# Transformer block with two attentions, routed experts and product-key experts

A Trainium2 kernel in raw Bass, and a series of changes to it. Each change is traced through the code, then its result is given.

The kernel keeps 32 tiles of 128 tokens in `x_all` and runs one instruction stream per engine, ordered against one another by counted semaphores. A first attention and the routing run in turns of 8 tiles; routed rows go through `slots` and `made` in DRAM, while four expert buffers in SBUF are loaded and reused; a second attention then runs in blocks of 4 tiles. In the last phase each turn takes two tiles: SP loads them into `xt[p]`, PE writes similarities, scores, hidden values and output sums into banks `4 * p` to `4 * p + 3`, ACT applies exponentials and Silu, and DVE picks the best key pairs that GpSimd and PE weigh and add. PSUM banks and `xt` buffers are reused every turn, and each reuse waits on a semaphore that shows the earlier reader is done.

## The inputs

The reference program's inputs, by name, type and shape:

~~~text
x: float32 [32, 128, 128]
ctx_1024: float32 [32, 77, 128]
L0_xattn_Wq: float32 [128, 128]
L0_xattn_bq: float32 [128]
L0_xattn_Wk: float32 [128, 128]
L0_xattn_bk: float32 [128]
L0_xattn_Wv: float32 [128, 128]
L0_xattn_bv: float32 [128]
L0_xattn_Wo: float32 [128, 128]
L0_xattn_bo: float32 [128]
L0_ffn_Wg: float32 [128, 16]
L0_ffn_w1: float32 [16, 128, 512]
L0_ffn_w2: float32 [16, 512, 128]
L1_ffn_W_up: float32 [512, 128]
L1_ffn_W_down: float32 [128, 512]
L1_ffn_W_q: float32 [512, 128]
L1_ffn_keys: float32 [4, 64, 2, 64]
L1_ffn_down_embed: float32 [512, 128]
L1_ffn_up_embed: float32 [512, 128]
~~~

## The kernel

This version passes the check below. Parts that the changes do not touch are left out, as marked.

~~~python
from contextlib import ExitStack
import numpy as np
import concourse.bass as bass
from concourse import mybir
F32 = mybir.dt.float32
BF16 = mybir.dt.bfloat16
U32 = mybir.dt.uint32
ALU = mybir.AluOpType
ACT = mybir.ActivationFunctionType
AXX = mybir.AxisListType.X
P = 128
D = 128
NT = 32
BT = 4
TT = 2 * BT
NB = NT // BT
NI = NB // 2
TK = 77
HEADS_A = 16
DH = D // HEADS_A
KJ = TK // HEADS_A
KA = KJ * HEADS_A
NE = 16
CAP = NT * P // NE
F = 512
FC = F // P
NBUF = 4
HP = 4
NK = 64
TOP = 8
PE_N = 512
XI = PE_N // NK
LATE = 4
SUMS = TOP + (TOP - 1) * LATE
DENSE = XI * NK
WIDE = DENSE + SUMS
ROOM = WIDE + SUMS
HD = 1
LAST_HEADS = (1, 2, 3, 0)
EPS = 1e-5
MASKED = -1e30
DUMP = NT * P
class Steps:
    def __init__(self, eng, sem):
        self.eng, self.sem, self.n = eng, sem, 0
    def turn(self):
        self.eng.sem_clear(self.sem)
        self.n = 0
    def mark(self, ins):
        ins.then_inc(self.sem, 1)
        self.n += 1
        return self.n
    def need(self, n):
        self.eng.wait_ge(self.sem, n)
    def __call__(self, ins):
        self.need(self.mark(ins))
def program(nc, a):
    with ExitStack() as ctx:
        def sb(name, shape, dt=F32):
            return ctx.enter_context(nc.sbuf_tensor(f"{name}_sb", shape, dt))
        def sem(name):
            return ctx.enter_context(nc.semaphore(name))
        bank = [ctx.enter_context(nc.psum_tensor(f"bank{n}", [P, 512], F32)) for n in range(8)]
        two = range(2)
        x_all = sb("x_all", [P, NT, D])
        ctx_nat = sb("ctx_nat", [TK, NT, D])
        ctx_t = sb("ctx_t", [P, NT, TK])
        ident = sb("ident", [P, P])
        head_mask = sb("head_mask", [P, KA])
        before = sb("before", [P, P], BF16)
        ones_bf = sb("ones_bf", [P, P], BF16)
        causal = sb("causal", [P, TK])
        expert_less = sb("expert_less", [P, NE])
        centre = sb("centre", [P, P])
        dump_row = sb("dump_row", [P, NT])
        minus_half = sb("minus_half", [P, TT])
        eps1 = sb("eps1", [P, 1])
        eps_d = sb("eps_d", [P, 1])
        arena = sb("arena", [P, 4, HP * ROOM])
        vv = [arena[:, p, :].rearrange("p (h w) -> p h w", h=HP) for p in two]
        pp = [arena[:, 2 + p, 0:HP * WIDE].rearrange("p (h w) -> p h w", h=HP) for p in two]
        zeros = arena[:, 2, 0:1024]
        he = [arena[:, 0, p * FC * CAP:(p + 1) * FC * CAP].rearrange("p (c s) -> p c s", c=FC) for p in two]
        xe = [arena[:, 1, b * CAP:(b + 1) * CAP].rearrange("p (s d) -> p s d", s=2) for b in range(NBUF)]
        xe_t = [arena[:, 1, (NBUF + p) * CAP:(NBUF + p + 1) * CAP] for p in two]
# ... lines 86 to 176 left out
        y_out = [sem(f"y_out{p}") for p in two]
        made_row_ready = sem("made_row_ready")
        gathered = [sem(f"gathered{n}") for n in range(NB)]
        cc_mm, cc_ready = sem("cc_mm"), sem("cc_ready")
        (x2_ready, cstat2_ready, crstd2_ready, cstat3_ready, crstd3_ready, cxnt_mm, cxnt_ready, csc_mm, cmax_ready, cbias_ready, cexp_ready, cpt_mm,
         cpt_ready, co_mm, x3_ready, croot3_ready) = map(sem, (
            "x2_ready cstat2_ready crstd2_ready cstat3_ready crstd3_ready cxnt_mm cxnt_ready csc_mm cmax_ready cbias_ready cexp_ready cpt_mm "
            "cpt_ready co_mm x3_ready croot3_ready").split())
        (down_mm, xt3_mm, xt3_ready, cxh_ready, sim_mm, sim_ready, score_mm, up_mm, h1_ready, near_ready, vv_ready,
         best_ready, own_ready, bexp_ready, norm_ready, pp_ready, picked_ready, weighed, silu_ready, tail_ready, wt_mm,
         out_mm, x4_ready) = map(sem, (
            "down_mm xt3_mm xt3_ready cxh_ready sim_mm sim_ready score_mm up_mm h1_ready near_ready vv_ready "
            "best_ready own_ready bexp_ready norm_ready pp_ready picked_ready weighed silu_ready tail_ready wt_mm "
            "out_mm x4_ready").split())
        xt_in = [sem(f"xt_in{p}") for p in two]
        wt_ready = [sem(f"wt_ready{p}") for p in two]
        def sims(p):
            return bank[4 * p + 1][:, :].rearrange("p (s h k) -> p s h k", s=2, h=HP)
        def top_y(p):
            return sims(p)[:, 0][:, :, 0:TOP]
        def most(p):
            return sims(p)[:, 0][:, :, TOP]
        stored = [sem(f"stored{p}") for p in two]
        ctx_row = ctx_t[:, :, :].rearrange("p n k -> p (n k)")
        pieces = [(lo, min(lo + 512, NT * TK)) for lo in range(0, NT * TK, 512)]
        block = ctx.enter_context(nc.Block())
        FIRST = 0
        def load_expert(eng, e, b):
            eng.dma_start(w1[b][:, :], a["w1"][bass.ds(e, 1), :, :].rearrange("o m f -> m (o f)")).then_inc(w_in[b], 16)
            eng.dma_start(w2[b][:, :, :], a["w2"][bass.ds(e, 1), :, :].rearrange("o (c f) m -> f (o c) m", c=FC)
                          ).then_inc(w_in[b], 16)
        x_rows = a["x"].rearrange("b t d -> t b d")
        out_rows = a["out"].rearrange("b t d -> t b d")
        def begin(eng, sems, by=1):
            for s in sems:
                eng.sem_inc(s, by)
        def hold(eng, s, value):
            eng.wait_ge(s, value)
            eng.sem_inc(held, 1)
        @block.sync
        def _(sp):
            begin(sp, (*x_in, *xe_in, *y_out, *xt_in), 16)
            def load_blocks(i):
                for p in two:
                    sp.wait_ge(x_in[p], 16 + 32 * i)
                    sp.dma_start(x_all[:, bass.ds(i * TT + p * BT, BT), :],
                                 x_rows[:, bass.ds(i * TT + p * BT, BT), :]).then_inc(x_in[p], 16)
                    sp.dma_start(ctx_t[:, bass.ds(i * TT + p * BT, BT), :],
                                 a["ctx_t"][:, bass.ds(i * TT + p * BT, BT), :]).then_inc(x_in[p], 16)
            load_blocks(0)
            load_blocks(1)
            sp.dma_start(wq1[:, :, :], a["w_q"].rearrange("(c q) d -> q c d", q=P)).then_inc(wts_z, 16)
            sp.dma_start(keys1[:, :, :], a["keys"]).then_inc(wts_z, 16)
            for b in range(NBUF):
                load_expert(sp, b, b)
            sp.dma_start(ctx_nat[:, :, :], a["ctx"].rearrange("b k d -> k b d")).then_inc(ctx_in, 16)
            for t, src in ((w_up_t[:, :], a["w_up_t"]), (w_down_t[:, :, :], a["w_down_t"].rearrange("(c i) d -> i c d", c=FC)),
                           (down_t[:, :], a["down_t"]), (up_e[:, :, :], a["up_e"].rearrange("(c i) d -> i c d", c=FC))):
                sp.dma_start(t, src).then_inc(wts_d, 16)
            with sp.Fori(2, NI) as i:
                load_blocks(i)
            for n in two:
                for p in two:
                    sp.wait_ge(scattered[n][p], 16 * BT * (NI // 2))
            def load_slots(i, b):
                sp.wait_ge(xe_in[b], 16 + 16 * i)
                sp.dma_start(xe[b][:, :, :],
                             a["slots"][bass.ds(i * NBUF * CAP + b * CAP, CAP), :].rearrange("(s p) d -> p s d", p=P)
                             ).then_inc(xe_in[b], 16)
            def experts(i, more):
                for b in range(NBUF):
                    if more:
                        sp.wait_ge(xet_mm, 1 + NBUF * i + b + 1)
                        load_slots(i + 1, b)
                    sp.wait_ge(y_ready, 1 + NBUF * i + b + 1)
                    sp.dma_start(a["made"][bass.ds(i * NBUF * CAP + b * CAP, CAP), :].rearrange("(s p) d -> p s d", p=P),
                                 ye[b % 2][:, :, :]).then_inc(y_out[b % 2], 16)
                    if more:
                        load_expert(sp, i * NBUF + NBUF + b, b)
            for b in range(NBUF):
                load_slots(0, b)
            with sp.Fori(0, NE // NBUF - 1) as i:
                experts(i, True)
            experts(NE // NBUF - 1, False)
            def load_d(i):
                for p in two:
                    sp.wait_ge(up_mm, 1 + 2 * i)
                    sp.wait_ge(xt_in[p], 16 + 16 * i)
                    sp.dma_start(xt[p][:, :], x3_t[:, bass.ds(i * 2 + p, 1), :].rearrange("d o t -> d (o t)")
                                 ).then_inc(xt_in[p], 16)
            def store_d(i):
                for p in two:
                    sp.wait_ge(x4_ready, 1 + 2 * i + p + 1)
                    sp.dma_start(out_rows[:, bass.ds(i * 2 + p, 1), :],
                                 x_all[:, bass.ds(i * 2 + p, 1), :]).then_inc(stored[p], 16)
            sp.wait_ge(xt3_ready, 1)
            load_d(0)
            load_d(1)
            sp.wait_ge(xt3_ready, NB)
            with sp.Fori(2, NT // 2) as i:
                load_d(i)
                store_d(i - 2)
            store_d(NT // 2 - 2)
            store_d(NT // 2 - 1)
            for p in two:
                sp.wait_ge(stored[p], 16 * (NT // 2))
        @block.gpsimd
        def _(pool):
# ... lines 285 to 289 left out
            step(pool.memset(head_mask[:, :], 1.0))
            step(pool.affine_select(out=hm, in_=hm, compare_op=ALU.is_ge, fill=0.0, base=0,
                                    pattern=[[0, KJ], [-DH, HEADS_A]], channel_multiplier=1))
            step(pool.affine_select(out=hm, in_=hm, compare_op=ALU.is_ge, fill=0.0, base=DH - 1,
                                    pattern=[[0, KJ], [DH, HEADS_A]], channel_multiplier=-1))
            step(pool.memset(minus_half[:, :], -0.5))
# ... lines 296 to 310 left out
            def roots1(i):
# ... lines 312 to 316 left out
                step(pool.tensor_tensor(nb[:, :], mv[:, :, 0], rstd[:, :], ALU.mult))
                pool.tensor_scalar(nb[:, :], nb[:, :], -1.0, None, ALU.mult).then_inc(rstd1_ready, 1)
            def roots2(i):
                pool.wait_ge(stat2_ready, 2 * i + 2)
# ... lines 321 to 324 left out
                step(pool.tensor_tensor(nb2[:, :], mv2[:, :, 0], rstd2[:, :], ALU.mult))
                pool.tensor_scalar(nb2[:, :], nb2[:, :], -1.0, None, ALU.mult).then_inc(rstd2_ready, 1)
            def counts(i):
                pool.wait_ge(oh_ready, i + 1)
# ... lines 329 to 331 left out
                pool.wait_ge(loc_mm, i + 1)
                pool.tensor_tensor(carry[:, :], carry[:, :], oh_sums[:, 0, :], ALU.add).then_inc(carry_ready, 1)
            def rows(i):
                tiles = slice(i * TT, i * TT + TT)
# ... lines 336 to 371 left out
            def gathers(g):
                for n in range(g * BT, g * BT + BT):
                    pool.indirect_dma_start(out=made_x[:, n, :], out_offset=None, in_=a["made"],
                                            in_offset=bass.IndirectOffsetOnAxis(ap=made_row[:, n:n + 1], axis=0)
                                            ).then_inc(gathered[g], 16)
            def biases3(g):
# ... lines 378 to 381 left out
                step(pool.tensor_tensor(cnb[p][:, :], cmv3[p][:, :, 0], crstd[p][:, :], ALU.mult))
                pool.tensor_scalar(cnb[p][:, :], cnb[p][:, :], -1.0, None, ALU.mult).then_inc(crstd3_ready, 1)
            for p in two:
                pool.wait_ge(y_out[p], 16 + 16 * (NE // 2))
# ... lines 386 to 394 left out
            def sums(i, p):
                pool.wait_ge(near_ready, 2 * i + p + 1)
                pool.tensor_tensor(vv[p][:, 0:HP - 1, 0:DENSE].rearrange("p h (i j) -> p h i j", i=XI),
                                   near[p][:, 0:HP - 1, TOP:2 * TOP].unsqueeze(3).broadcast_to([P, HP - 1, XI, NK]),
                                   sim_y[p][:, :, :].unsqueeze(2).broadcast_to([P, HP - 1, XI, NK]),
                                   ALU.add).then_inc(vv_ready, 1)
            def weigh(i, p):
                pool.wait_ge(pp_ready, 2 * i + p + 1)
                pool.wait_ge(picked_ready, 1 + 2 * i + p + 1)
                pool.tensor_tensor(pp[p][:, :, :], pp[p][:, :, :], picked[p][:, :, :], ALU.mult).then_inc(weighed, 1)
            with pool.Fori(0, NT // 2 - 1) as i:
                sums(i, 0)
# ... lines 407 to 412 left out
            pool.wait_ge(pp_ready, NT)
            pool.wait_ge(picked_ready, 1 + NT)
            for h in LAST_HEADS:
                pool.tensor_tensor(pp[1][:, h, :], pp[1][:, h, :], picked[1][:, h, :], ALU.mult).then_inc(weighed, 1)
        @block.scalar
        def _(act):
# ... lines 419 to 427 left out
            def copy(done, dst, src):
                act.activation(dst, src, ACT.Copy).then_inc(done, 1)
            def normalise(first, dst, scale, bias, done):
                for t in range(BT):
                    ins = act.activation(dst[:, t, :], x_all[:, first + t, :], ACT.Identity,
                                         bias=bias[:, t:t + 1], scale=scale[:, t:t + 1])
                ins.then_inc(done, 1)
            def normalised(i, p):
                act.wait_ge(rstd1_ready, i + 1)
                if i:
                    act.wait_ge(xnt_mm, 2 * (i - 1) + p + 1)
                normalise(i * TT + p * BT, xn[p], rstd[:, p * BT:p * BT + BT], nb[:, p * BT:p * BT + BT], xn_ready)
            def tokens_out(i, p):
                act.wait_ge(xnt_mm, 2 * i + p + 1)
                if i:
                    act.wait_ge(sc_mm, 2 * (i - 1) + p + 1)
                copy(xnt_ready, xn_t[p][:, :, :], bank[2 + p][:, :].rearrange("p (b t) -> p b t", b=BT))
            def keys_out(i, p):
                act.wait_ge(g_mm, 2 * i + p + 1)
                if i:
                    act.wait_ge(sc_mm, 2 * (i - 1) + p + 1)
                copy(g_ready, gk[p][:, :, :], bank[p][:, 0:BT * KA].rearrange("p (b k) -> p b k", b=BT))
            def exps(i, p):
                act.wait_ge(shift_ready, 2 * i + p + 1)
                act.activation(attn[p][:, :, :], attn[p][:, :, :], ACT.Exp, scale=DH ** -0.5).then_inc(exp_ready, 1)
            def probabilities_out(i, p):
                act.wait_ge(at_mm, 2 * i + p + 1)
                if i:
                    act.wait_ge(o_mm, 2 * (i - 1) + p + 1)
                copy(at_ready, attn_t[p][:, :, :], bank[4 + p][0:KA, :].rearrange("p (b t) -> p b t", b=BT))
            def attended_out(i, p):
                act.wait_ge(xht_mm, 2 * i + p + 1)
                if i:
                    act.wait_ge(lg_mm, 2 * (i - 1) + p + 1)
                copy(xht_ready, xh_t[p], bank[6][:, :].rearrange("p (b t) -> p b t", b=BT))
            def slot_rows(i, p):
                act.wait_ge(rstd2_ready, i + 1)
                if i >= 2:
                    act.wait_ge(scattered[i % 2][p], 16 * BT * (i // 2))
                normalise(i * TT + p * BT, rows_of[i % 2][p], rstd2[:, p * BT:p * BT + BT], nb2[:, p * BT:p * BT + BT], xh_ready)
            def choice_exps(i):
                act.wait_ge(lshift_ready, i + 1)
                act.activation(lexp[:, :, :], lexp[:, :, :], ACT.Exp).then_inc(lexp_ready, 1)
            def turn(i, j, more):
                exps(i, 0)
                if j is not None:
                    slot_rows(j, 1)
                probabilities_out(i, 0)
                exps(i, 1)
                probabilities_out(i, 1)
                attended_out(i, 0)
                if more:
                    normalised(i + 1, 0)
                    normalised(i + 1, 1)
                attended_out(i, 1)
                if j is not None:
                    choice_exps(j)
                if more:
                    keys_out(i + 1, 0)
                    tokens_out(i + 1, 0)
                    keys_out(i + 1, 1)
                slot_rows(i, 0)
                if more:
                    tokens_out(i + 1, 1)
# ... lines 492 to 505 left out
                def slots_out(b):
                    act.wait_ge(h_mm, 1 + NBUF * i + max(b - 1, 0))
                    act.wait_ge(xet_mm, 1 + NBUF * i + b + 1)
                    copy(xet_ready, xe_t[b % 2][:, :], bank[b % 2][:, 0:CAP])
# ... lines 510 to 520 left out
            def tokens_out(g):
                act.wait_ge(cxnt_mm, g + 1)
                if g >= 2:
                    act.wait_ge(csc_mm, g - 1)
                copy(cxnt_ready, xn_t[g % 2][:, :, :], bank[4 * (g % 2)][:, :].rearrange("p (b t) -> p b t", b=BT))
# ... lines 526 to 550 left out
            def probabilities_out(g):
                act.wait_ge(cpt_mm, g + 1)
                if g >= 2:
                    act.wait_ge(co_mm, g - 1)
                copy(cpt_ready, p_t[g % 2][:, :, :], bank[4 * (g % 2) + 2][0:TK, :].rearrange("p (b t) -> p b t", b=BT))
            def last_tokens(g):
                act.wait_ge(crstd3_ready, g + 1)
                if g >= 2:
                    act.wait_ge(xt3_mm, g - 1)
                normalise(g * BT, xh[g % 2], crstd[g % 2], cnb[g % 2], cxh_ready)
            def last_tokens_out(g):
                act.wait_ge(xt3_mm, g + 1)
                copy(xt3_ready, x3_t[:, g * BT:g * BT + BT, :],
                     bank[4 * (g % 2) + 3][:, :].rearrange("p (b t) -> p b t", b=BT))
# ... lines 565 to 592 left out
            def hidden(i, p):
                act.wait_ge(up_mm, 1 + 2 * i + p + 1)
                act.activation(h1[p][:, :, :], bank[4 * p][:, :].rearrange("p (c t) -> p c t", c=FC), ACT.Silu
                               ).then_inc(h1_ready, 1)
            def best_exps(i):
                for p in two:
                    act.wait_ge(best_ready, 1 + 2 * i + p + 1)
                    act.activation(bexp[p][:, :, :], best[p][:, :, :], ACT.Exp).then_inc(bexp_ready, 1)
            def exps(i, p):
                act.wait_ge(best_ready, 1 + 2 * i + p + 1)
# ... lines 603 to 605 left out
                act.wait_ge(own_ready, 2 * i + p + 1)
                act.activation(pp[p][:, :, :], vv[p][:, :, 0:WIDE], ACT.Exp).then_inc(pp_ready, 1)
            def silus(i, p):
                act.wait_ge(norm_ready, 2 * i + p + 1)
# ... lines 610 to 613 left out
            def weights_out(i, p):
                act.wait_ge(wt_mm, 2 * i + p + 1)
                copy(wt_ready[p], w_t[p][:, :, :], bank[4 * p][:, :].rearrange("p (c t) -> p c t", c=FC))
            def turn(i, j, more):
                if j is not None:
                    silus(j, 1)
                exps(i, 0)
                best_exps(i)
                if j is not None:
                    weights_out(j, 0)
                    weights_out(j, 1)
                if more:
                    similarities(i + 1, 0)
                    similarities(i + 1, 1)
                exps(i, 1)
                act.preload_act_table(ACT.Silu)
                silus(i, 0)
                if more:
                    hidden(i + 1, 0)
                    hidden(i + 1, 1)
# ... lines 634 to 651 left out
        def _(pe):
            begin(pe, (xet_mm, h_mm, y_mm, up_mm))
            pe.wait_ge(consts, 1)
            def tile(i, p, t):
                return x_all[:, i * TT + p * BT + t, :]
# ... lines 657 to 664 left out
            def projected_keys(i, p):
                pe.wait_ge(km_ready, 2 * i + p + 1)
                pe.wait_ge(vm_ready, 2 * i + p + 1)
                pe.matmul(bank[p][:, 0:BT * KA], wq[:, :], km[p][:, :, :].rearrange("p b k -> p (b k)"),
                          start=True, stop=True).then_inc(g_mm, 1)
            def values(i, p):
                pe.wait_ge(g_ready, 2 * i + p + 1)
                for t in range(BT):
                    ins = pe.matmul(bank[p][0:KA, t * D:(t + 1) * D], vm[p][:, t, :], wo_t[:, :], start=True, stop=True)
                ins.then_inc(u_mm, 1)
            def tokens_t(i, p):
# ... lines 676 to 680 left out
                ins.then_inc(xnt_mm, 1)
            def scores(i, p):
                pe.wait_ge(xnt_ready, 2 * i + p + 1)
                pe.wait_ge(g_ready, 2 * i + p + 1)
                pe.wait_ge(wg_ready, 1)
                pe.matmul(bank[2 + p][:, 0:BT * KA], bq_rows[:, :], km[p][:, :, :].rearrange("p b k -> p (b k)"),
                          start=True, stop=False)
                for t in range(BT):
                    ins = pe.matmul(bank[2 + p][:, t * KA:(t + 1) * KA], xn_t[p][:, t, :], gk[p][:, t, :],
                                    start=False, stop=t == BT - 1)
                ins.then_inc(sc_mm, 1)
# ... lines 692 to 720 left out
            def places(i):
# ... lines 722 to 730 left out
                pe.matmul(o.rearrange("p (b e) -> p b e", b=TT), ones_bf[:, :],
                          carry[:, :].unsqueeze(1).broadcast_to([P, TT, NE]), start=False, stop=True).then_inc(loc_mm, 1)
            pe.wait_ge(wts_kv, 64)
            keys_values(0, 0)
# ... lines 735 to 741 left out
            tokens_t(0, 1)
            def turn(i, j, more):
                scores(i, 0)
                if j is not None:
                    places(j)
                values(i, 0)
                scores(i, 1)
                probabilities_t(i, 0)
                values(i, 1)
                attention(i, 0)
                if more:
                    keys_values(i + 1, 0)
                probabilities_t(i, 1)
                attended_t(i, 0)
                if more:
                    keys_values(i + 1, 1)
                attention(i, 1)
                if more:
                    projected_keys(i + 1, 0)
                logits(i, 0)
                attended_t(i, 1)
                if more:
                    projected_keys(i + 1, 1)
                    tokens_t(i + 1, 0)
                logits(i, 1)
                if more:
                    tokens_t(i + 1, 1)
# ... lines 769 to 821 left out
            def tile(n):
                return x_all[:, n, :]
            def tokens_t(g):
# ... lines 825 to 829 left out
                ins.then_inc(cxnt_mm, 1)
            def scores(g):
                p = g % 2
                pe.wait_ge(cxnt_ready, g + 1)
                if g >= 2:
                    pe.wait_ge(cmax_ready, g - 1)
                for t in range(BT):
                    ins = pe.matmul(bank[4 * p + 1][:, t * TK:(t + 1) * TK], xn_t[p][:, t, :], ctx_t[:, g * BT + t, :],
                                    start=True, stop=True)
                ins.then_inc(csc_mm, 1)
# ... lines 840 to 856 left out
            def last_tokens_t(g):
                p = g % 2
                pe.wait_ge(x3_ready, g + 1)
                pe.wait_ge(cxh_ready, g + 1)
                for t in range(BT):
                    ins = pe.transpose(bank[4 * p + 3][:, t * P:(t + 1) * P], xh[p][:, t, :], ident[:, :])
                ins.then_inc(xt3_mm, 1)
            tokens_t(0)
            scores(0)
            tokens_t(1)
            probabilities_t(0)
            scores(1)
            for g in range(NB - 1):
                attention(g)
# ... lines 871 to 875 left out
                if g + 2 < NB:
                    scores(g + 2)
            attention(NB - 1)
            last_tokens_t(NB - 2)
            pe.wait_ge(wts_d, 64)
            def keys(i):
                for p in two:
                    pe.wait_ge(xt_in[p], 32 + 16 * i)
                    pe.wait_ge(best_ready, 1 + 2 * i - 2 + p + 1 if i is not FIRST else 1)
                    pe.matmul(bank[4 * p + 1][:, :], xt[p][:, :], z1[:, :], start=True, stop=True).then_inc(sim_mm, 1)
            def up(i, p):
                pe.wait_ge(h1_ready, 1 + 2 * i - 2 + p + 1 if i is not FIRST else 1)
                for c in range(FC):
                    ins = pe.matmul(bank[4 * p][:, c * P:(c + 1) * P], w_up_t[:, c * P:(c + 1) * P], xt[p][:, :],
                                    start=True, stop=True)
                ins.then_inc(up_mm, 1)
            def scores(i, p):
                pe.wait_ge(picked_ready, 1 + 2 * i - 2 + p + 1 if i is not FIRST else 1)
                pe.matmul(bank[4 * p + 2][:, :], xt[p][:, :], down_t[:, :], start=True, stop=True).then_inc(score_mm, 1)
            def down(i, p):
                pe.wait_ge(h1_ready, 1 + 2 * i + p + 1)
                pe.wait_ge(x4_ready, 1 + 2 * i - 2 + p + 1 if i is not FIRST else 1)
                for c in range(FC):
                    pe.matmul(bank[4 * p + 3][:, 0:D], h1[p][:, c, :], w_down_t[:, c, :], start=c == 0, stop=False)
            def back(j, p, more=True):
                pe.wait_ge(tail_ready, 2 * j + p + 1)
                if more:
                    pe.wait_ge(h1_ready, 1 + 2 * j + 2 + p + 1)
                for c in range(FC):
                    for h in range(HP):
                        n = P - 1 if c == FC - 1 and h > 0 else P
                        ins = pe.matmul(bank[4 * p][0:n, c * P:(c + 1) * P], pp[p][:, h, c * P:c * P + n], ident[:, :],
                                        is_transpose=True, start=h == 0, stop=h == HP - 1)
                ins.then_inc(wt_mm, 1)
            def add_experts(j, p):
                pe.wait_ge(wt_ready[p], 1 + j + 1)
                for c in range(FC):
                    ins = pe.matmul(bank[4 * p + 3][:, 0:D], w_t[p][:, c, :], up_e[:, c, :], start=False, stop=c == FC - 1)
                ins.then_inc(out_mm, 1)
            def turn(i, j, more):
                if j is not None:
                    back(j, 0)
                    back(j, 1)
                if more:
                    keys(i + 1)
                if j is not None:
                    add_experts(j, 0)
                    add_experts(j, 1)
                for p in two:
                    down(i, p)
                    if more:
                        scores(i + 1, p)
                        up(i + 1, p)
            pe.wait_ge(cmax_ready, NB)
            keys(FIRST)
            for p in two:
                scores(FIRST, p)
            for p in two:
                up(FIRST, p)
            last_tokens_t(NB - 1)
            pe.wait_ge(xt3_ready, NB)
            turn(FIRST, None, True)
            with pe.Fori(1, NT // 2 - 1) as i:
                turn(i, i - 1, True)
            turn(NT // 2 - 1, NT // 2 - 2, False)
            back(NT // 2 - 1, 0, more=False)
            pe.wait_ge(cleared, 1)
            for n, h in enumerate(LAST_HEADS):
                pe.wait_ge(silu_ready, NT + n)
                for c in range(FC):
                    if h == 0 and c == FC - 1:
                        pe.wait_ge(tail_ready, NT)
                    rows = P - 1 if c == FC - 1 and h > 0 else P
                    ins = pe.matmul(bank[4][0:rows, c * P:(c + 1) * P], pp[1][:, h, c * P:c * P + rows], ident[:, :],
                                    is_transpose=True, start=False, stop=n == HP - 1, skip_group_check=True)
            ins.then_inc(wt_mm, 1)
            for p in two:
                add_experts(NT // 2 - 1, p)
        @block.vector
        def _(dve):
            begin(dve, (y_ready, x4_ready, best_ready, picked_ready))
            step = Steps(dve, dve_steps)
            def own_tile(i, p, t):
                return x_all[:, i * TT + p * BT + t, :]
            def own_statistics(i, p, bn, mv, done):
                for t in range(BT):
                    ins = dve.bn_stats(bn[:, p * BT + t, :], own_tile(i, p, t))
                step(ins)
                for t in range(BT):
                    ins = dve.bn_aggr(mv[:, p * BT + t, :], bn[:, p * BT + t, :])
                ins.then_inc(done, 1)
            def statistics1(i, p):
                if i:
                    dve.wait_ge(rstd1_ready, i)
                hold(dve, x_in[p], 16 + 32 * i + 32)
                own_statistics(i, p, bn, mv, stat1_ready)
            def keys_values(i, p):
# ... lines 973 to 977 left out
                for v, (dst, bias, done) in enumerate(((km, bk, km_ready), (vm, bv, vm_ready))):
                    dve.scalar_tensor_tensor(out=dst[p][:, :, :], in0=kv[:, v], scalar=bias[:, 0:1],
                                             in1=head_mask[:, :].unsqueeze(1).broadcast_to([P, BT, KA]),
                                             op0=ALU.add, op1=ALU.mult).then_inc(done, 1)
            def values(i, p):
                dve.wait_ge(u_mm, 2 * i + p + 1)
                if i:
                    dve.wait_ge(o_mm, 2 * (i - 1) + p + 1)
                dve.scalar_tensor_tensor(out=uv[p][:, :, :], in0=bo_rows[:, :].unsqueeze(1).broadcast_to([KA, BT, D]),
                                         scalar=1.0 / HEADS_A,
                                         in1=bank[p][0:KA, :].rearrange("p (b d) -> p b d", b=BT),
                                         op0=ALU.mult, op1=ALU.add).then_inc(u_ready, 1)
            def shift(i, p):
                dve.wait_ge(sc_mm, 2 * i + p + 1)
# ... lines 992 to 996 left out
                dve.tensor_tensor(attn[p][:, :, :].rearrange("p b (j h) -> p b j h", j=KJ), s,
                                  m.unsqueeze(2).broadcast_to([P, BT, KJ, HEADS_A]), ALU.subtract).then_inc(shift_ready, 1)
            def divide(i, p):
                dve.wait_ge(exp_ready, 2 * i + p + 1)
# ... lines 1001 to 1003 left out
                step(dve.reciprocal(ssum[p][:, :], ssum[p][:, :]))
                dve.tensor_tensor(s, s, m.unsqueeze(2).broadcast_to([P, BT, KJ, HEADS_A]), ALU.mult).then_inc(attn_ready, 1)
            def add_attention(i, p):
                blk = x_all[:, i * TT + p * BT:i * TT + p * BT + BT, :]
                dve.wait_ge(o_mm, 2 * i + p + 1)
                dve.tensor_tensor(blk, blk, bank[4 + p][:, :].rearrange("p (b d) -> p b d", b=BT), ALU.add).then_inc(x1_ready, 1)
            def statistics2(i, p):
                if i:
                    dve.wait_ge(rstd2_ready, i)
                hold(dve, x1_ready, 2 * i + p + 1)
                own_statistics(i, p, bn2, mv2, stat2_ready)
# ... lines 1015 to 1028 left out
            def choice_shift(i):
# ... lines 1030 to 1032 left out
                dve.tensor_tensor(lexp[:, :, :], logit[:, :, :], rstd2[:, :].unsqueeze(2).broadcast_to([P, TT, NE]),
                                  ALU.mult).then_inc(lshift_ready, 1)
            def locations(i):
                dve.wait_ge(loc_mm, i + 1)
# ... lines 1037 to 1039 left out
                dve.tensor_tensor(place[:, :, :], onehot[:, :, :],
                                  bank[7][:, 256:256 + TT * NE].rearrange("p (b e) -> p b e", b=TT),
                                  ALU.mult).then_inc(loc_read, 1)
                dve.wait_ge(loc_read, i + 1)
                dve.tensor_reduce(loc[:, :], place[:, :, :], AXX, ALU.add).then_inc(loc_ready, 1)
            def gates(i):
                dve.wait_ge(lexp_ready, i + 1)
# ... lines 1047 to 1049 left out
                step(dve.tensor_tensor(gate[:, i * TT:i * TT + TT], lsum[:, :], valid[:, :], ALU.mult))
            def turn(i, j, more):
                shift(i, 0)
                if j is not None:
                    locations(j)
                divide(i, 0)
                values(i, 0)
                shift(i, 1)
                if more:
                    statistics1(i + 1, 0)
                divide(i, 1)
                add_attention(i, 0)
                values(i, 1)
                statistics2(i, 0)
                if more:
                    keys_values(i + 1, 0)
                add_attention(i, 1)
                if more:
                    keys_values(i + 1, 1)
                statistics2(i, 1)
                if i + 2 < NI:
                    statistics1(i + 2, 1)
                if j is not None:
                    gates(j)
                choices(i)
                choice_shift(i)
# ... lines 1076 to 1080 left out
            dve.wait_ge(wts_a, 16 * 5)
            dve.tensor_copy(bq_rows[:, :], bq[:, :].broadcast_to([P, P])).then_inc(wg_ready, 1)
            keys_values(0, 0)
            keys_values(0, 1)
# ... lines 1085 to 1116 left out
            def tile(n):
                return x_all[:, n, :]
# ... lines 1119 to 1132 left out
            def statistics2(g):
                if g >= 2:
                    dve.wait_ge(crstd2_ready, g - 1)
                hold(dve, x2_ready, g + 1)
                statistics(g, cbn2, cmv2, cstat2_ready)
# ... lines 1138 to 1150 left out
            def biases(g):
                p = g % 2
                dve.wait_ge(crstd2_ready, g + 1)
                dve.wait_ge(cmax_ready, g + 1)
                dve.tensor_tensor(cbias[p][:, :], cmax[p][:, :], cscale[p][:, :], ALU.mult).then_inc(cbias_ready, 1)
            def shares(g):
                p = g % 2
                dve.wait_ge(cexp_ready, g + 1)
                step(dve.reciprocal(csum[p][:, :], csum[p][:, :]))
# ... lines 1160 to 1190 left out
            def near_tops(i, p):
                hold(dve, sim_ready, 2 * i + p + 1)
                for h in range(HP):
                    ins = dve.max(first[p][:, h, 0:TOP], sims(p)[:, 0, h, 0:NK - XI])
                step(ins)
                for h in range(HP):
                    ins = dve.max(top_y(p)[:, h, :], sims(p)[:, 1, h, :])
                for h in range(HP):
                    ins = dve.max(first[p][:, h, 2 * TOP:3 * TOP], first[p][:, h, 0:2 * TOP])
                step(ins)
                step(dve.tensor_tensor(most(p), first[p][:, :, 2 * TOP], top_y(p)[:, :, 0], ALU.add))
                dve.tensor_tensor(near[p][:, :, :], first[p][:, :, :], most(p).unsqueeze(2).broadcast_to([P, HP, 3 * TOP]),
                                  ALU.subtract).then_inc(near_ready, 1)
            def own_sums(i, p):
                dve.wait_ge(near_ready, 2 * i + p + 1)
                dve.tensor_tensor(vv[p][:, HP - 1, 0:DENSE].rearrange("p (i j) -> p i j", i=XI),
                                  near[p][:, HP - 1, TOP:2 * TOP].unsqueeze(2).broadcast_to([P, XI, NK]),
                                  sims(p)[:, 1, HP - 1, :].unsqueeze(1).broadcast_to([P, XI, NK]),
                                  ALU.add).then_inc(own_ready, 1)
            def best_pairs(i, p):
                dve.wait_ge(near_ready, 2 * i + p + 1)
                top = top_y(p)
                dst = vv[p][:, :, DENSE:ROOM].rearrange("p h (s w) -> p h s w", s=2)
                firsts = near[p][:, :, :].rearrange("p h (s k) -> p h s k", s=3)[:, :, 0:3:2]
                dve.tensor_tensor(dst[:, :, :, 0:TOP], firsts[:, :, :, 0:1].broadcast_to([P, HP, 2, TOP]),
                                  top.unsqueeze(2).broadcast_to([P, HP, 2, TOP]), ALU.add)
                for s in two:
                    ins = dve.tensor_tensor(dst[:, :, s, TOP:SUMS].rearrange("p h (r c) -> p h r c", c=LATE),
                                            firsts[:, :, s, 1:TOP].unsqueeze(3).broadcast_to([P, HP, TOP - 1, LATE]),
                                            top[:, :, 0:LATE].unsqueeze(2).broadcast_to([P, HP, TOP - 1, LATE]), ALU.add)
                step(ins)
                for h in range(HP):
                    ins = dve.max(best[p][:, h, :], vv[p][:, h, WIDE:ROOM])
                ins.then_inc(best_ready, 1)
            def pick(i, p):
                got = bank[4 * p + 2]
                dve.wait_ge(best_ready, 1 + 2 * i + p + 1)
                dve.wait_ge(vv_ready, 2 * i + p + 1)
                dve.wait_ge(own_ready, 2 * i + p + 1)
                dve.wait_ge(score_mm, 2 * i + p + 1)
                for lo, hi, scores in ((DENSE, WIDE, got[:, PE_N - 1:PE_N].broadcast_to([P, SUMS])), (0, DENSE, got[:, :])):
                    for h in range(HP):
                        ins = dve.scalar_tensor_tensor(out=picked[p][:, h, lo:hi], in0=vv[p][:, h, lo:hi],
                                                       scalar=best[p][:, h, TOP - 1:TOP], in1=scores,
                                                       op0=ALU.is_ge, op1=ALU.mult)
                ins.then_inc(picked_ready, 1)
            def norms(i, p):
                dve.wait_ge(bexp_ready, 2 * i + p + 1)
                step(dve.tensor_reduce(bsum[p][:, :], bexp[p][:, :, :], AXX, ALU.add))
                dve.reciprocal(bsum[p][:, :], bsum[p][:, :]).then_inc(norm_ready, 1)
            def tail(j, p, last=None):
                dve.wait_ge(silu_ready, 2 * j + p + 1 if last is None else NT + HP - 1)
                dve.tensor_reduce(pp[p][:, 0, PE_N - 1:PE_N], pp[p][:, :, PE_N - 1:WIDE], mybir.AxisListType.XY, ALU.add
                                  ).then_inc(tail_ready, 1)
            def result(j, p):
                dve.wait_ge(out_mm, 2 * j + p + 1)
                xs = x_all[:, bass.ds(2 * j + p, 1), :].rearrange("p o d -> p (o d)")
                dve.tensor_tensor(xs, xs, bank[4 * p + 3][:, 0:D], ALU.add).then_inc(x4_ready, 1)
            def turn(i, j, more):
                step.turn()
                best_pairs(i, 1)
                if j is not None:
                    tail(j, 1)
                pick(i, 0)
                norms(i, 0)
                pick(i, 1)
                if j is not None:
                    result(j, 0)
                norms(i, 1)
                if j is not None:
                    result(j, 1)
                if more:
                    near_tops(i + 1, 0)
                    own_sums(i + 1, 0)
                    best_pairs(i + 1, 0)
                tail(i, 0)
                if more:
                    near_tops(i + 1, 1)
                    own_sums(i + 1, 1)
# ... lines 1270 to 1276 left out
            with dve.Fori(1, NT // 2 - 1) as i:
                turn(i, i - 1, True)
            turn(NT // 2 - 1, NT // 2 - 2, False)
            dve.wait_ge(h1_ready, 1 + NT)
            dve.memset(bank[4][:, :], 0.0).then_inc(cleared, 1)
# ... lines 1282 to 1284 left out
def kernel(**inputs):
# ... lines 1286 to 1300 left out
    args = {name: nc.dram_tensor(name, value.shape, F32, kind="ExternalInput").ap() for name, value in arrays.items()}
    args["out"] = nc.dram_tensor("out", (NT, P, D), F32, kind="ExternalOutput").ap()
    args["slots"] = nc.dram_tensor("slots", (DUMP + NT * P, D), F32, kind="Internal").ap()
    args["made"] = nc.dram_tensor("made", (NE * CAP, D), F32, kind="Internal").ap()
# ... lines 1305 to 1307 left out
~~~

## The check

Each version is built for the chip and then run in the instruction-level simulator with its race detector on. The run must end, and the outputs must be finite and agree with the reference within bounds. A version can fail by a data race (a PSUM bank conflict among them), a semaphore race, a deadlock, NaN or inf, wrong values, a read of memory that it has not written, or a refusal by the build. The simulator fills memory that was never written with NaN and refuses most reads of bytes that still belong to an earlier tile.

## Change 1, to the kernel above

This one passes the check and is taken as given; some later changes start from it.

~~~diff
--- before.py
+++ after.py
@@ -60,7 +60,8 @@
             return ctx.enter_context(nc.sbuf_tensor(f"{name}_sb", shape, dt))
         def sem(name):
             return ctx.enter_context(nc.semaphore(name))
-        bank = [ctx.enter_context(nc.psum_tensor(f"bank{n}", [P, 512], F32)) for n in range(8)]
+        banks = ctx.enter_context(nc.psum_tensor("banks", [P, 8 * 512], F32))
+        bank = [banks[:, n * 512:(n + 1) * 512] for n in range(8)]
         two = range(2)
         x_all = sb("x_all", [P, NT, D])
         ctx_nat = sb("ctx_nat", [TK, NT, D])
@@ -192,6 +193,10 @@
         wt_ready = [sem(f"wt_ready{p}") for p in two]
         def sims(p):
             return bank[4 * p + 1][:, :].rearrange("p (s h k) -> p s h k", s=2, h=HP)
+        def scores_of(p):
+            return banks[:, (4 * p + 2) * 512:(4 * p + 2) * 512 + WIDE]
+        def results(p):
+            return bank[4 * p + 3][:, P:P + D]
         def top_y(p):
             return sims(p)[:, 0][:, :, 0:TOP]
         def most(p):
@@ -891,12 +896,18 @@
                 ins.then_inc(up_mm, 1)
             def scores(i, p):
                 pe.wait_ge(picked_ready, 1 + 2 * i - 2 + p + 1 if i is not FIRST else 1)
-                pe.matmul(bank[4 * p + 2][:, :], xt[p][:, :], down_t[:, :], start=True, stop=True).then_inc(score_mm, 1)
+                pe.matmul(bank[4 * p + 2][:, :], xt[p][:, :], down_t[:, :], start=True, stop=True)
+            def last_scores(p, first=False):
+                pe.matmul(bank[4 * p + 3][:, 0:SUMS], xt[p][:, :], down_t[:, PE_N - 1:PE_N].broadcast_to([P, SUMS]),
+                          start=first, stop=True, skip_group_check=True).then_inc(score_mm, 1)
             def down(i, p):
                 pe.wait_ge(h1_ready, 1 + 2 * i + p + 1)
-                pe.wait_ge(x4_ready, 1 + 2 * i - 2 + p + 1 if i is not FIRST else 1)
+                if i is not FIRST:
+                    pe.wait_ge(x4_ready, 1 + 2 * i - 2 + p + 1)
+                else:
+                    pe.wait_ge(picked_ready, 1 + p + 1)
                 for c in range(FC):
-                    pe.matmul(bank[4 * p + 3][:, 0:D], h1[p][:, c, :], w_down_t[:, c, :], start=c == 0, stop=False)
+                    pe.matmul(results(p), h1[p][:, c, :], w_down_t[:, c, :], start=c == 0, stop=False)
             def back(j, p, more=True):
                 pe.wait_ge(tail_ready, 2 * j + p + 1)
                 if more:
@@ -907,10 +918,12 @@
                         ins = pe.matmul(bank[4 * p][0:n, c * P:(c + 1) * P], pp[p][:, h, c * P:c * P + n], ident[:, :],
                                         is_transpose=True, start=h == 0, stop=h == HP - 1)
                 ins.then_inc(wt_mm, 1)
-            def add_experts(j, p):
+            def add_experts(j, p, more=True):
                 pe.wait_ge(wt_ready[p], 1 + j + 1)
+                if more:
+                    pe.wait_ge(picked_ready, 1 + 2 * j + 2 + p + 1)
                 for c in range(FC):
-                    ins = pe.matmul(bank[4 * p + 3][:, 0:D], w_t[p][:, c, :], up_e[:, c, :], start=False, stop=c == FC - 1)
+                    ins = pe.matmul(results(p), w_t[p][:, c, :], up_e[:, c, :], start=False, stop=c == FC - 1)
                 ins.then_inc(out_mm, 1)
             def turn(i, j, more):
                 if j is not None:
@@ -925,15 +938,17 @@
                     down(i, p)
                     if more:
                         scores(i + 1, p)
+                        last_scores(p)
                         up(i + 1, p)
             pe.wait_ge(cmax_ready, NB)
             keys(FIRST)
             for p in two:
                 scores(FIRST, p)
-            for p in two:
-                up(FIRST, p)
             last_tokens_t(NB - 1)
             pe.wait_ge(xt3_ready, NB)
+            for p in two:
+                last_scores(p, first=True)
+                up(FIRST, p)
             turn(FIRST, None, True)
             with pe.Fori(1, NT // 2 - 1) as i:
                 turn(i, i - 1, True)
@@ -950,7 +965,7 @@
                                     is_transpose=True, start=False, stop=n == HP - 1, skip_group_check=True)
             ins.then_inc(wt_mm, 1)
             for p in two:
-                add_experts(NT // 2 - 1, p)
+                add_experts(NT // 2 - 1, p, more=False)
         @block.vector
         def _(dve):
             begin(dve, (y_ready, x4_ready, best_ready, picked_ready))
@@ -1228,11 +1243,10 @@
                 dve.wait_ge(vv_ready, 2 * i + p + 1)
                 dve.wait_ge(own_ready, 2 * i + p + 1)
                 dve.wait_ge(score_mm, 2 * i + p + 1)
-                for lo, hi, scores in ((DENSE, WIDE, got[:, PE_N - 1:PE_N].broadcast_to([P, SUMS])), (0, DENSE, got[:, :])):
-                    for h in range(HP):
-                        ins = dve.scalar_tensor_tensor(out=picked[p][:, h, lo:hi], in0=vv[p][:, h, lo:hi],
-                                                       scalar=best[p][:, h, TOP - 1:TOP], in1=scores,
-                                                       op0=ALU.is_ge, op1=ALU.mult)
+                for h in range(HP):
+                    ins = dve.scalar_tensor_tensor(out=picked[p][:, h, :], in0=vv[p][:, h, 0:WIDE],
+                                                   scalar=best[p][:, h, TOP - 1:TOP], in1=scores_of(p),
+                                                   op0=ALU.is_ge, op1=ALU.mult)
                 ins.then_inc(picked_ready, 1)
             def norms(i, p):
                 dve.wait_ge(bexp_ready, 2 * i + p + 1)
@@ -1245,7 +1259,7 @@
             def result(j, p):
                 dve.wait_ge(out_mm, 2 * j + p + 1)
                 xs = x_all[:, bass.ds(2 * j + p, 1), :].rearrange("p o d -> p (o d)")
-                dve.tensor_tensor(xs, xs, bank[4 * p + 3][:, 0:D], ALU.add).then_inc(x4_ready, 1)
+                dve.tensor_tensor(xs, xs, results(p), ALU.add).then_inc(x4_ready, 1)
             def turn(i, j, more):
                 step.turn()
                 best_pairs(i, 1)
~~~

## Change 2, on top of change 1

~~~diff
--- before.py
+++ after.py
@@ -897,9 +897,9 @@
             def scores(i, p):
                 pe.wait_ge(picked_ready, 1 + 2 * i - 2 + p + 1 if i is not FIRST else 1)
                 pe.matmul(bank[4 * p + 2][:, :], xt[p][:, :], down_t[:, :], start=True, stop=True)
-            def last_scores(p, first=False):
+            def last_scores(p):
                 pe.matmul(bank[4 * p + 3][:, 0:SUMS], xt[p][:, :], down_t[:, PE_N - 1:PE_N].broadcast_to([P, SUMS]),
-                          start=first, stop=True, skip_group_check=True).then_inc(score_mm, 1)
+                          start=True, stop=True).then_inc(score_mm, 1)
             def down(i, p):
                 pe.wait_ge(h1_ready, 1 + 2 * i + p + 1)
                 if i is not FIRST:
@@ -944,11 +944,12 @@
             keys(FIRST)
             for p in two:
                 scores(FIRST, p)
+            for p in two:
+                up(FIRST, p)
             last_tokens_t(NB - 1)
             pe.wait_ge(xt3_ready, NB)
             for p in two:
-                last_scores(p, first=True)
-                up(FIRST, p)
+                last_scores(p)
             turn(FIRST, None, True)
             with pe.Fori(1, NT // 2 - 1) as i:
                 turn(i, i - 1, True)
@@ -1238,7 +1239,6 @@
                     ins = dve.max(best[p][:, h, :], vv[p][:, h, WIDE:ROOM])
                 ins.then_inc(best_ready, 1)
             def pick(i, p):
-                got = bank[4 * p + 2]
                 dve.wait_ge(best_ready, 1 + 2 * i + p + 1)
                 dve.wait_ge(vv_ready, 2 * i + p + 1)
                 dve.wait_ge(own_ready, 2 * i + p + 1)
~~~

The change gives every `last_scores` matmul `start=True`, issues both `up(FIRST, p)` before `last_tokens_t(NB - 1)` and `last_scores`, and deletes the name `got`. Two things are to be checked: whether `xt[p]` still holds the first tile when `last_scores` reads it, given `load_d`'s wait on `up_mm`, and whether the partial sum `down` leaves in `results(p)` is still accumulated onto by `add_experts`.

`xt_in[0]` begins at 16 and `load_d(0)` raises it to 32. `keys(FIRST)` waits for that 32, and `last_scores` has no wait of its own. SP runs `load_d(1)` directly after `load_d(0)`, behind `up_mm` at `1 + 2 * i`, which is 3, and `xt_in[p]` at 32. `begin` gives `up_mm` 1, and the two `up(FIRST, p)` raise it to 2 and 3 before `last_tokens_t(NB - 1)`.

From then on SP may write tiles 2 and 3 over `xt[0]` and `xt[1]`, while PE still has to pass `pe.wait_ge(xt3_ready, NB)` before `last_scores(p)` reads them. SP's own wait for `NB` stands after `load_d(1)` and does not hold that load back. Write and read of `xt[0]` are unordered, a data race.

The second place is broken as well. Within a turn `last_scores(p)` follows `down(i, p)`, and `start=True` clears the written bits of the whole 2 KiB bank, so the first `add_experts` matmul overwrites the partial sum. The race is met first, because the prologue's `last_scores` precede every `down`.

Verdict: it fails with a data race.

Result: the version failed with a data race.

~~~text
RaceCondition: Single-core race (core 0)
READ(xt0_sb) without proper synchronization with prior op WRITE(xt0_sb) that updates xt_in0 to 48, but this READ only waited on xt_in0 >= 32. The prior op is SDMA packets on HWDGE queue of SP (qSPDynamicHW) engines 0,1,2,3,4,5,6,7,8,9,10,11,12,13,14,15 (#89 on engine 0).
Prior Instruction I-292 :  SP DMACopy wait:S[xt_in0]>=32 out=[dt.float32@xt0_sb_set:[[128, 128], [1, 128]]] in=[dt.float32@x3_t_sb_set+256:[[4096, 128], [1, 128]]] queue=qSPDynamicHW mode=Copy oob_is_err=True cce_op=AluOpType.bypass single_packet=False ant_dge_precooked=False  update:S[xt_in0]+=16
[cut]
~~~

## Change 3, on top of change 1

~~~diff
--- before.py
+++ after.py
@@ -37,6 +37,7 @@
 ROOM = WIDE + SUMS
 HD = 1
 LAST_HEADS = (1, 2, 3, 0)
+HALVES = (slice(0, HP // 2), slice(HP // 2, HP))
 EPS = 1e-5
 MASKED = -1e30
 DUMP = NT * P
@@ -265,7 +266,8 @@
             experts(NE // NBUF - 1, False)
             def load_d(i):
                 for p in two:
-                    sp.wait_ge(up_mm, 1 + 2 * i)
+                    if i is not FIRST:
+                        sp.wait_ge(score_mm, 2 * i - 2 + p + 1)
                     sp.wait_ge(xt_in[p], 16 + 16 * i)
                     sp.dma_start(xt[p][:, :], x3_t[:, bass.ds(i * 2 + p, 1), :].rearrange("d o t -> d (o t)")
                                  ).then_inc(xt_in[p], 16)
@@ -1238,7 +1240,6 @@
                     ins = dve.max(best[p][:, h, :], vv[p][:, h, WIDE:ROOM])
                 ins.then_inc(best_ready, 1)
             def pick(i, p):
-                got = bank[4 * p + 2]
                 dve.wait_ge(best_ready, 1 + 2 * i + p + 1)
                 dve.wait_ge(vv_ready, 2 * i + p + 1)
                 dve.wait_ge(own_ready, 2 * i + p + 1)
~~~

The change makes `load_d` wait on `score_mm` per buffer instead of on `up_mm`, with no such wait for the first tile pair, adds the constant `HALVES`, and deletes `got`. Two things are to be checked: whether the count `2 * i - 2 + p + 1` names the previous `last_scores` on `xt[p]` for every `i`, and whether every matmul reading `xt[p]` has finished when that wait passes.

`score_mm` starts at 0 and only `last_scores` increments it: to 1 and 2 in the prologue, then by two in each turn but the last, buffer 0 before buffer 1. The `last_scores` of pair i - 1 on `xt[p]` therefore brings it to 2(i - 1) + p + 1, which is `2 * i - 2 + p + 1`. For pair 0 the dropped wait asked for a count of 1, which `begin` gives `up_mm` at the start. The count names the right matmul.

`xt[p]` is read by `keys`, `scores`, `last_scores` and `up`. In the prologue `last_scores(p, first=True)` is followed by `up(FIRST, p)`, whose `FC` = 4 matmuls stream `xt[p][:, :]`. By the Trainium skill's page "TensorE: Matmul & The Clock Gate" matmuls complete in program order, so `score_mm` at 1 proves the matmuls up to `last_scores(0)` finished and says nothing of the four behind it.

Before it writes `xt[0]`, `load_d(1)` has one other wait, `xt_in[0]` at 32, which `load_d(0)` met. SP can then write tile 2 into `xt[0]` while `up(FIRST, 0)` still reads tile 0. No line orders the two, a data race.

Verdict: it fails with a data race.

Result: the version failed with a data race.

~~~text
RaceCondition: Single-core race (core 0)
WRITE(xt0_sb) without proper synchronization with prior op READ(xt0_sb) which is PE instruction #699, but this WRITE is only synchronized with PE instructions through #695. The current op is SDMA packets on HWDGE queue of SP (qSPDynamicHW) engines 0,1,2,3,4,5,6,7,8,9,10,11,12,13,14,15 (#89 on engine 0).
Prior Instruction I-2397 :  PE Matmult out=[dt.float32@banks_set+384:[[4096, 128], [1, 128]]] in=[dt.float32@xt0_sb_set:[[128, 128], [1, 128]], dt.float32@w_up_t_sb_set+384:[[512, 128], [1, 128]]] start_tensor_calc=True stop_tensor_calc=True tile_size=(128, 128) tile_position=(0, 0)  update:S[up_mm]++1
[cut]
~~~

## Change 4, to the kernel above

~~~diff
--- before.py
+++ after.py
@@ -60,7 +60,8 @@
             return ctx.enter_context(nc.sbuf_tensor(f"{name}_sb", shape, dt))
         def sem(name):
             return ctx.enter_context(nc.semaphore(name))
-        bank = [ctx.enter_context(nc.psum_tensor(f"bank{n}", [P, 512], F32)) for n in range(8)]
+        banks = ctx.enter_context(nc.psum_tensor("banks", [P, 8 * 512], F32))
+        bank = [banks[:, n * 512:(n + 1) * 512] for n in range(8)]
         two = range(2)
         x_all = sb("x_all", [P, NT, D])
         ctx_nat = sb("ctx_nat", [TK, NT, D])
~~~

The change replaces the eight separate PSUM tensors with one tensor `banks` of `8 * 512` columns and makes each `bank[n]` a 512-column slice of it. Two things are to be checked: whether each `bank[n]` occupies exactly one 2 KiB PSUM bank, and whether every later slice, `rearrange` and matmul output taken from `bank[n]` addresses the same partitions and columns as before.

`banks` has `8 * 512` float32 columns, so 16 KiB per partition. The Trainium skill's page "PSUM — Partial Sum Buffer" gives PSUM 16 KiB per partition in eight banks of 2 KiB, so the tensor fills PSUM and can only begin at its start. `banks[:, n * 512:(n + 1) * 512]` begins at byte 2048n and is 2048 bytes long, so each `bank[n]` is exactly one bank and no two entries share one.

The printed uses index `bank[n]` first and then call `rearrange` or pass it on, so their columns count from the slice's own start. The full-width output `bank[4 * p + 2][:, :]` is 512 columns, and `bank[7][:, 256:256 + TT * NE]` ends at column 384, both inside one bank. Partitions come from dim 0, whose step is now the 4096-column row of `banks`. The `rearrange` calls split only the column dimension, so `bank[4 + p][0:KA, :]` still covers partitions 0 to 63. No wait or increment moves, so every bank's writers and readers keep their order.

Verdict: it passes the check.

Result: the version passed the check.
